# A change to a kernel

A Trainium2 kernel in raw Bass. Each change is traced through the code before it is run; then its result is given, and at the end why.

## The inputs

The reference program's inputs, by name, type and shape:

~~~text
L0_attn_a_x: float32 [2, 1024, 256]
L0_attn_a_Wq: float32 [256, 256]
L0_attn_a_Wk: float32 [256, 64]
L0_attn_a_Wv: float32 [256, 64]
L0_attn_a_Wo: float32 [256, 256]
L0_attn_a_b_out: float32 [256]
L0_attn_b_W_in: float32 [768, 256]
L0_attn_b_b_in: float32 [768]
L0_attn_b_W_out: float32 [256, 256]
L0_attn_b_b_out: float32 [256]
L0_ffn_Wr: float32 [256, 4]
L0_ffn_br: float32 [4]
L0_ffn_Wg: float32 [4, 256, 1024]
L0_ffn_Wu: float32 [4, 256, 1024]
L0_ffn_Wd: float32 [4, 1024, 256]
L1_attn_a_Wq: float32 [256, 256]
L1_attn_a_bq: float32 [256]
L1_attn_a_Wk: float32 [256, 256]
L1_attn_a_bk: float32 [256]
L1_attn_a_Wv: float32 [256, 256]
L1_attn_a_bv: float32 [256]
L1_attn_a_Wo: float32 [256, 256]
L1_attn_a_bo: float32 [256]
L1_attn_b_Wq: float32 [256, 256]
L1_attn_b_bq: float32 [256]
L1_attn_b_Wk: float32 [64, 256]
L1_attn_b_bk: float32 [64]
L1_attn_b_Wv: float32 [64, 256]
L1_attn_b_bv: float32 [64]
L1_attn_b_Wo: float32 [256, 256]
L1_attn_b_bo: float32 [256]
L1_ffn_gate_w: float32 [256, 8]
L1_ffn_w_gate: float32 [8, 256, 176]
L1_ffn_w_up: float32 [8, 256, 176]
L1_ffn_w_down: float32 [8, 176, 256]
L1_ffn_sw_gate: float32 [256, 352]
L1_ffn_sw_up: float32 [256, 352]
L1_ffn_sw_down: float32 [352, 256]
~~~

## The kernel

This version passes the check below. Parts that the changes do not touch are left out, as marked.

~~~python
from contextlib import ExitStack
import concourse.bass as bass
from concourse import mybir
ALU = mybir.AluOpType
ACT = mybir.ActivationFunctionType
AX_X = mybir.AxisListType.X
F32 = mybir.dt.float32
BF16 = mybir.dt.bfloat16
U32 = mybir.dt.uint32
P = 128
D = 256
FT = D // P
NB, SEQ = 2, 1024
NTOK = NB * SEQ
NT = NTOK // P
BT = SEQ // P
NG = NT // 4
# ... lines 18 to 20 left out
GQ = 4
QK_COLS = D + D // GQ
NEG = -1e30
COLS = [(half, j) for half in range(2) for j in range(4 * half + 4)]
STEPS = [(i, j, c) for c, (half, j) in enumerate(COLS) for i in range(max(j, 4 * half), 4 * half + 4)]
LAST_STEP = [max(s for s, step in enumerate(STEPS) if step[2] == c) for c in range(len(COLS))]
MAX_STEPS = [(0, i, h) for i in range(4) for h in (0, 2)] + [(1, i, h) for i in range(4, 8) for h in range(GQ)]
# ... lines 28 to 33 stand in the diff
    def __init__(self, max_at, turn_max1, turn_out1, turn_out0, turn_max0, values_at, acc_out1, acc_out0, own_at=()):
        self.max_at, self.own_at = max_at, own_at
        self.turn_max1, self.turn_out1, self.turn_out0, self.turn_max0 = turn_max1, turn_out1, turn_out0, turn_max0
        self.values_at, self.acc_out1, self.acc_out0 = values_at, acc_out1, acc_out0
    def maxima(self, s):
        return [k for k, at in enumerate(self.max_at) if at == s]
# ... lines 40 to 56 left out
class Core:
    def __init__(self, nc, ctx):
# ... lines 59 to 61 left out
        self.yt = self.sb("y_t", [P, FT, NTOK], F32)
        self.cx_pad = self.sb("ctx", [P, NT * D + D], F32)
        self.cx = self.cx_pad[:, 0:NT * D]
        self.stats = self.sb("ln_stats", [P, NT, 6], F32)
        self.mv = self.sb("ln_mv", [P, NT, 2], F32)
        self.rstd = self.sb("ln_rstd", [P, NT], F32)
        self.vareps = self.sb("ln_vareps", [P, NT], F32)
        self.mhalf = self.sb("minus_half", [P, NT], F32)
# ... lines 70 to 75 stand in the diff
        self.sorted = nc.dram_tensor("sorted_rows", [L1_TILES * P, D], F32, kind="Internal").ap()
        self.results = nc.dram_tensor("result_rows", [L1_TILES * P, D], F32, kind="Internal").ap()
        self.zeros_out = self.sem("zeros_out")
    def sb(self, name, shape, dt):
        return self.ctx.enter_context(self.nc.sbuf_tensor(name, shape, dt))
    def sem(self, name):
        return self.ctx.enter_context(self.nc.semaphore(name))
# ... lines 83 to 87 left out
    def __init__(self, region, at=0):
        self.region, self.at = region, at
    def take(self, free, dt=F32, parts=P):
        n = 1
        for f in free:
            n *= f
        words = n if dt == F32 else (n + 1) // 2
        v = self.region[0:parts, self.at:self.at + words]
        self.at += words
        assert self.at <= self.region.shape[1], self.at
        if dt != F32:
            v = v.bitcast(dt)
        if len(free) == 2:
            v = v.rearrange("p (a b) -> p a b", a=free[0])
        if len(free) == 3:
            v = v.rearrange("p (a b c) -> p a b c", a=free[0], b=free[1])
        return v
# ... lines 105 to 109 left out
        self.sem, self.base = sem, base
    def at(self, n):
        return n + self.base if self.base else n
# ... lines 113 to 125 left out
    def scalar(self, act): pass
    def tensor(self, pe): pass
    def vector(self, dve): pass
class Start(Stage):
    def __init__(self, c, x, identf, identb):
        self.c, self.x_dram, self.identf, self.identb = c, x, identf, identb
# ... lines 132 to 137 stand in the diff
        x = self.x_dram.rearrange("b (t p) d -> p (b t) d", p=P)
        for g in range(NG):
            sp.dma_start(c.x[:, 4 * g:4 * g + 4, :], x[:, 4 * g:4 * g + 4, :]).then_inc(self.x_in[g], 16)
        sp.dma_start(c.identf[:, :], self.identf).then_inc(self.const_in, 16)
        sp.dma_start(c.identb[:, :], self.identb).then_inc(self.const_in, 16)
# ... lines 143 to 147 left out
    def gpsimd(self, pool):
        c = self.c
        pool.memset(c.mhalf[:, :], -0.5).then_inc(self.consts, 1)
        pool.memset(c.half[:, :], 0.5).then_inc(self.consts, 1)
        pool.memset(self.zeros, 0.0).then_inc(self.consts, 1)
# ... lines 153 to 160 stand in the diff
        self.stat = c.shared_sem("ln_stat")
        self.aggr = c.shared_sem("ln_aggr")
        self.veps = c.shared_sem("ln_veps")
        self.rstd = c.shared_sem("ln_rstd")
        self.norm = c.shared_sem("ln_norm")
        self.turned = c.shared_sem("ln_turned")
        self.yt0 = c.shared_sem("ln_yt0")
        self.yt1 = c.shared_sem("ln_yt1")
    def ready(self, eng, g):
        eng.wait_ge(self.yt0, NG * self.k + g + 1)
        eng.wait_ge(self.yt1, NG * self.k + g + 1)
    def normed(self, eng, t):
        eng.wait_ge(self.norm, NT * self.k + t + 1)
    def vector(self, dve):
# ... lines 175 to 181 left out
        def normalize(g):
            dve.wait_ge(self.rstd, NG * k + g + 1)
            for t in range(4 * g, 4 * g + 4):
                dve.tensor_scalar(c.yn[:, t, :], c.x[:, t, :], c.mv[:, t, 0:1], c.rstd[:, t:t + 1],
                                  ALU.subtract, ALU.mult).then_inc(self.norm, 1)
        def copies(g):
            dve.wait_ge(self.turned, FT * (NG * k + g + 1))
            dve.tensor_copy(c.yt[:, 1, 512 * g:512 * g + 512], c.bank[5 + 2 * (g % 2)][:, :]).then_inc(self.yt1, 1)
# ... lines 190 to 210 left out
    def tensor(self, pe):
        c, k = self.c, self.k
        for g in range(NG):
            self.normed(pe, 4 * g + 3)
            for f in range(FT):
# ... lines 216 to 220 left out
                mm.then_inc(self.turned, 1)
    def scalar(self, act):
        c, k = self.c, self.k
        for g in range(NG):
            act.wait_ge(self.turned, FT * (NG * k + g) + 1)
            act.activation(c.yt[:, 0, 512 * g:512 * g + 512], c.bank[4 + 2 * (g % 2)][:, :],
                           ACT.Copy).then_inc(self.yt0, 1)
class Project(Stage):
    def __init__(self, c, k, source, w, before):
        self.c, self.k, self.source, self.w, self.before = c, k, source, w, before
        self.turned = c.shared_sem("project_turned")
        self.ot0 = c.shared_sem("project_ot0")
        self.ot1 = c.shared_sem("project_ot1")
        self.prod = c.shared_sem("project_prod")
        self.added = c.shared_sem("project_added")
    def tensor(self, pe):
        c, k = self.c, self.k
        def turn(g):
            self.before(pe, g)
            for f in range(FT):
                if g >= 2:
                    pe.wait_ge([self.ot0, self.ot1][f], NG * k + g - 1)
                for q in range(4):
                    mm = pe.transpose(c.bank[4 + 2 * (g % 2) + f][:, P * q:P * q + P],
                                      self.source(4 * g + q, f), c.identf[:, :])
                mm.then_inc(self.turned, 1)
        def multiply(g):
            pe.wait_ge(self.ot0, NG * k + g + 1)
            pe.wait_ge(self.ot1, NG * k + g + 1)
            for q in range(4):
                t = 4 * g + q
                if t >= 4:
                    pe.wait_ge(self.added, NT * k + t - 3)
                for f in range(FT):
                    mm = pe.matmul(c.bank[q][:, 0:D], c.yt[:, f, P * t:P * t + P], self.w(t, f),
                                   start=(f == 0), stop=(f == FT - 1))
                mm.then_inc(self.prod, 1)
# ... lines 258 to 262 left out
    def scalar(self, act):
        c, k = self.c, self.k
        for g in range(NG):
            act.wait_ge(self.turned, FT * (NG * k + g) + 1)
            act.activation(c.yt[:, 0, 512 * g:512 * g + 512], c.bank[4 + 2 * (g % 2)][:, :],
                           ACT.Copy).then_inc(self.ot0, 1)
    def copy(self, dve, g):
        c, k = self.c, self.k
        dve.wait_ge(self.turned, FT * (NG * k + g + 1))
        dve.tensor_copy(c.yt[:, 1, 512 * g:512 * g + 512], c.bank[5 + 2 * (g % 2)][:, :]).then_inc(self.ot1, 1)
    def vector(self, dve):
        self.copy(dve, 0)
    def finish_vector(self, dve, g):
# ... lines 276 to 278 left out
        for t in range(4 * g, 4 * g + 4):
            dve.wait_ge(self.prod, NT * k + t + 1)
# ... lines 281 to 284 left out
    def done(self, eng, g):
        eng.wait_ge(self.added, NT * self.k + 4 * g + 4)
class Attention(Stage):
    def __init__(self, c, name, ln, hd, w, wo, tables, bias, bias_out, mask_q, identb, side_loads, late_loads):
        self.c, self.ln, self.hd = c, ln, hd
        self.nkv = D // GQ // hd
        self.units = NB * self.nkv
        self.scale = float(hd) ** -0.5
# ... lines 293 to 295 left out
        self.terms = [(a, b) for a in range(3) for b in range(3) if a + b <= 2]
        self.krows = len(self.terms) * hd
        self.srows = self.krows + 3
        self.max_at = 64 if self.srows <= 64 else 0
        self.copies = (0, 64) if self.max_at else (0,)
        assert self.srows <= P
        nc = c.nc
        self.q_dram = nc.dram_tensor(name + "_q", [3, NB * D, SEQ], BF16, kind="Internal").ap()
        self.k_dram = nc.dram_tensor(name + "_k", [3, NB * D // GQ, SEQ], BF16, kind="Internal").ap()
# ... lines 305 to 311 left out
        self.kp = [r.take([SEQ], BF16) for _ in range(SLOTS)]
# ... lines 313 to 318 left out
        yn, yt = Carve(c.yn.rearrange("p t d -> p (t d)")), Carve(c.yt[:, 0, :])
        self.qp_words = [at.take([GQ * SEQ // 2]) for at in (yn, yn, yt)]
        self.qp = [words.bitcast(BF16).rearrange("p (h t) -> p h t", h=GQ) for words in self.qp_words]
        both = r.at
        self.w = r.take([FT, 3 * P])
        self.cos = r.take([BT, hd])
        self.sin = r.take([BT, hd])
        self.bias = r.take([3 * P])
        cx = Carve(c.cx)
# ... lines 328 to 335 stand in the diff
        self.p = [r.take([GQ, 4, P]) for _ in range(P_RING)]
# ... lines 337 to 361 stand in the diff
        with eng.Fori(0, rounds) as k:
            for i in range(1, SLOTS + 1):
                unit(k * SLOTS + i, i % SLOTS, left=ahead)
        for u in range(1 + rounds * SLOTS, self.units):
            unit(u, u % SLOTS, left=self.units - 1 - u)
# ... lines 367 to 406 left out
    def in_ring(self, eng, item):
        eng.wait_ge(self.ring.sem, self.ring.at(item + 1))
    def out_of_ring(self, eng, item):
        eng.wait_ge(self.ring_done.sem, self.ring_done.at(item + 1))
    def sync(self, sp):
        d, hd = self.dram, self.hd
        for dst, src in ((self.w, d["w"].rearrange("(f p) n -> p f n", p=P)),
# ... lines 414 to 416 left out
            sp.dma_start(dst, src).then_inc(self.w_in.sem, 16)
        for dst, src in ((self.wo, d["wo"].rearrange("(f p) n -> p f n", p=P)),
                         (self.bias_out, d["bias_out"].partition_broadcast(P)),
                         (self.mq, d["mq"])):
            sp.dma_start(dst, src).then_inc(self.wo_in.sem, 16)
# ... lines 422 to 439 stand in the diff
                         self.mrows[half][0:3 * GQ, :]).then_inc(self.m_in[half].sem, 16)
        for n in range(3 * NG):
            g, f = divmod(n, 3)
            b, at = divmod(512 * g, SEQ)
            rows = P if f < FT else QK_COLS - D
            if f < FT:
                dst = self.q_dram[:, b * D + P * f:b * D + P * f + P, at:at + 512]
            else:
                dst = self.k_dram[:, b * rows:b * rows + rows, at:at + 512]
# ... lines 449 to 465 stand in the diff
            if left > 1:
                self.in_ring(sp, self.ring_max(u + 1, 0))
                load(u + 2, (slot + 2) % SLOTS)
            if left:
                load_max(u + 1, 0, (slot + 1) % SLOTS)
            if isinstance(u, int) and self.side_loads:
                self.side_loads.pop(0)(sp)
        self.every_unit(sp, unit, ahead=2)
# ... lines 474 to 477 left out
    def gpsimd(self, pool):
        c, hd = self.c, self.hd
        self.ln.ready(pool, NG - 1)
        pads = [(parts, 0.0) for parts in self.mparts]
        for slot in range(SLOTS):
# ... lines 483 to 488 left out
        for n, (rows, value) in enumerate(pads):
            if n == 2 + self.slot_pads * 2:
                pool.wait_ge(self.prod.sem, self.prod.at(NT))
            if n:
                pool.wait_ge(self.pads.sem, self.pads.at(n))
            pool.memset(rows, value).then_inc(self.pads.sem, 1)
        pool.wait_ge(self.pads.sem, self.pads.at(len(pads)))
        pool.wait_ge(self.wo_in.sem, self.wo_in.at(16 * (5 if self.max_at else 3)))
# ... lines 497 to 500 left out
        def copy_v(u, slot):
            pool.tensor_copy(self.vp[slot][:, :, 0:hd],
                             v_flat[:, bass.ds(u * (BT * hd), BT * hd)].rearrange("p (b d) -> p b d", d=hd))\
                .then_inc(self.vp_in.sem, 1)
        def split_max(u, half):
            neg, rest = self.mneg[half], self.mrest[half]
            part = [self.mparts[half][:, :, GQ * i:GQ * i + GQ] for i in range(3)]
            done = u * 8 + 4 * half
# ... lines 509 to 512 left out
            pool.tensor_copy(part[0], neg).then_inc(self.m_neg.sem, 1)
            pool.wait_ge(self.m_neg.sem, self.m_neg.at(done + 1))
            pool.tensor_tensor(rest, neg, part[0], ALU.subtract).then_inc(self.m_neg.sem, 1)
            pool.wait_ge(self.m_neg.sem, self.m_neg.at(done + 2))
            pool.nop(nofuse=True)
            pool.tensor_copy(part[1], rest).then_inc(self.m_neg.sem, 1)
            pool.wait_ge(self.m_neg.sem, self.m_neg.at(done + 3))
            pool.tensor_tensor(part[2], rest, part[1], ALU.subtract).then_inc(self.m_neg.sem, 1)
            pool.wait_ge(self.m_neg.sem, self.m_neg.at(done + 4))
        def unit(u, slot, left):
            first = isinstance(u, int) and u == 0
# ... lines 524 to 540 left out
        pool.wait_ge(self.v_done.sem, self.v_done.at(NT))
        pool.wait_ge(self.pads.sem, self.pads.at(2 + self.slot_pads * SLOTS))
# ... lines 543 to 545 left out
    def vector(self, dve):
        c, hd = self.c, self.hd
        heads = QK_COLS // hd
        by_head = lambda z: z.rearrange("p (n d) -> p n d", d=hd)
        dve.wait_ge(self.w_in.sem, self.w_in.at(64))
        if hd != 8:
            dve.tensor_tensor(self.cos, self.cos, self.sin, ALU.add).then_inc(self.rotm.sem, 1)
        def rotate(t):
            bt = t % BT
            z = by_head(c.bank[t % 4][:, 0:QK_COLS])
            zv = by_head(c.bank[t % 4][:, QK_COLS:3 * P])
            a, b, out = self.rot[t % 2], self.rotb[t % 2], by_head(self.qk[t % 4])
            aa, bb = by_head(a), by_head(b)
            cos = over(self.cos[:, bt, :], 1, heads)
            v = self.v[:, (t // BT) * self.nkv:(t // BT + 1) * self.nkv, bt, :]
            dve.wait_ge(self.prod.sem, self.prod.at(t + 1))
            if t >= 4:
                dve.wait_ge(self.turned.sem, self.turned.at(3 * (t // 4)))
            if t >= 2:
                dve.wait_ge(self.qk_done.sem, self.qk_done.at(t - 1))
            if hd == 8:
                h = hd // 2
                dve.tensor_tensor(aa, z, cos, ALU.mult).then_inc(self.rotm.sem, 1)
                dve.tensor_tensor(bb[:, :, 0:h], z[:, :, h:hd], over(self.sin[:, bt, 0:h], 1, heads),
                                  ALU.mult).then_inc(self.rotm.sem, 1)
                dve.tensor_tensor(bb[:, :, h:hd], z[:, :, 0:h], over(self.sin[:, bt, h:hd], 1, heads),
                                  ALU.mult).then_inc(self.rotm.sem, 1)
                dve.tensor_copy(v, zv).then_inc(self.v_done.sem, 1)
                dve.wait_ge(self.rotm.sem, self.rotm.at(3 * t + 3))
                dve.tensor_tensor(out, aa, bb, ALU.add).then_inc(self.qk_done.sem, 1)
            else:
                dve.tensor_tensor(aa, z, by_head(self.bias[:, 0:QK_COLS]), ALU.add).then_inc(self.rotm.sem, 1)
# ... lines 578 to 606 stand in the diff
            bank = self.ring_bank(u, k)
            both = c.psum[:, bank:bank + 2, :]
            if half == 0:
                src, dst = both[:, :, 0:n], self.mneg[0][:, i, h:h + 2]
            else:
                src, dst = both.rearrange("p a b -> p (a b)")[:, 0:n], self.mneg[1][:, i - 4, h:h + 1]
# ... lines 613 to 615 left out
            dve.tensor_reduce(dst, src, AX_X, ALU.max, negate=True).then_inc(self.ring_done.sem, 1)
# ... lines 617 to 623 left out
        def normalize(u, half):
            z = c.bank[self.turn_out_bank(u, half)].rearrange("p (i h e) -> p i h e", i=4, e=32)
            at = u * (GQ * hd) + (u // self.nkv) * (BT * D - D) + 4 * half * D
            dst = c.cx_pad[:, bass.ds(at, 4 * D)].rearrange("p (i n) -> p i n", i=4)[:, :, 0:GQ * hd]
            self.in_ring(dve, self.ring_turn_out(u, half))
            dve.reciprocal(self.rden[half], z[:, :, :, hd]).then_inc(self.den.sem, 1)
            dve.wait_ge(self.den.sem, self.den.at(u * 2 + half + 1))
            dve.tensor_tensor(dst.rearrange("p i (h d) -> p i h d", d=hd), z[:, :, :, 0:hd],
                              over(self.rden[half], 3, hd), ALU.mult).then_inc(self.ring_done.sem, 1)
# ... lines 633 to 654 left out
            maximum(0, k)
        self.each_unit(unit)
        normalize(self.units - 1, 1)
# ... lines 658 to 682 stand in the diff
                self.in_ring(act, self.ring_turn_out(u - 1, half))
            act.activation(self.acc[half], c.bank[ACC_BANK][:, :], ACT.Copy).then_inc(self.acc_out.sem, 1)
        def unit(u, slot, left):
            first = isinstance(u, int) and u == 0
            for s, (i, j, col) in enumerate(STEPS):
                act.wait_ge(self.st.sem, self.st.at(u * len(STEPS) + s + 1))
                if not (first and col < P_RING):
                    act.wait_ge(self.pv.sem, self.pv.at(u * len(COLS) + (col + 1 - P_RING)))
                act.activation(self.p[col % P_RING][:, :, i % 4, :],
                               c.bank[ST_BANKS[s % 3]].rearrange("p (h t) -> p h t", h=GQ), ACT.Exp,
                               scale=self.scale).then_inc(self.exp.sem, 1)
                if s == self.order.acc_out1 and not first:
                    acc_out(u - 1, 1)
                if s == self.order.acc_out0:
                    acc_out(u, 0)
        self.each_unit(unit)
        acc_out(self.units - 1, 1)
# ... lines 700 to 730 stand in the diff
        def max_scores(u, k, slot):
# ... lines 732 to 739 stand in the diff
            for b in range(2):
                bank = c.bank[self.ring_bank(u, k) + b]
                head = h + b if half == 0 else h
                q = qp[lo_row:hi_row, head, P * i:P * i + P]
# ... lines 744 to 746 left out
                mm = pe.matmul(bank[:, 0:n], q, kp[lo_row:hi_row, lo:lo + n], start=True, stop=not diag,
                               skip_group_check=True)
                if diag and self.max_at:
                    pe.matmul(bank[:, n - P:n], self.ident_low[64:P], self.mq_low[64:P], start=False, stop=False,
                              skip_group_check=True)
                    mm = pe.matmul(bank[:, n - 64:n], c.identb[64:P, :], self.mq[64:P, 64:P], start=False, stop=True,
                                   skip_group_check=True)
                elif diag:
                    mm = pe.matmul(bank[:, n - P:n], c.identb[:, :], self.mq, start=False, stop=True,
                                   skip_group_check=True)
            mm.then_inc(self.ring.sem, 1)
        def turn_max(u, half):
# ... lines 759 to 763 left out
            mm.then_inc(self.ring.sem, 1)
        def turn_out(u, half):
            pe.wait_ge(self.acc_out.sem, self.acc_out.at(u * 2 + half + 1))
            self.out_of_ring(pe, self.ring_turn_out(u, half) - 2)
            for i in range(4):
                mm = pe.transpose(c.bank[self.turn_out_bank(u, half)][:, P * i:P * i + P],
                                  self.acc[half][:, P * i:P * i + P], c.identf[:, :])
# ... lines 771 to 776 stand in the diff
            if not (first and s < 3):
                pe.wait_ge(self.exp.sem, self.exp.at(u * len(STEPS) + (s - 2)))
            bank = c.bank[ST_BANKS[s % 3]]
            mm = pe.matmul(bank[:, :], self.kp[slot][0:self.srows, P * j:P * j + P],
                           self.qp[slot][0:self.srows, :, P * i:P * i + P],
                           start=True, stop=True)
            mm.then_inc(self.st.sem, 1)
        def values(u, col, slot, first):
            half, j = COLS[col]
            if col == 0:
                pe.wait_ge(self.vp_in.sem, self.vp_in.at(u + 1))
# ... lines 788 to 797 left out
        def unit(u, slot, left):
            first = u == 0
            order = self.first_order if first else self.order
            for s in range(len(STEPS)):
# ... lines 802 to 817 left out
                for late, col in order.values(s):
                    if not late:
                        values(u, col, slot, first)
                    elif not first:
                        values(u - 1, col, (slot - 1) % SLOTS, False)
        for k in range(8):
            max_scores(0, k, 0)
# ... lines 825 to 831 stand in the diff
                values(self.units - 1, col, (self.units - 1) % SLOTS, False)
        turn_out(self.units - 1, 1)
    def source(self, t, f):
        return self.c.cx[:, D * t + P * f:D * t + P * f + P]
# ... lines 836 to 838 left out
class Routing(Stage):
    def __init__(self, c, kind, ln, experts, top, w, bias, const, carve, **more):
        self.c, self.ln, self.e, self.top, self.dram_w, self.dram_b = c, ln, experts, top, w, bias
# ... lines 842 to 877 left out
    def sync(self, sp):
        sp.dma_start(self.w, self.dram_w.rearrange("(f p) e -> p f e", p=P)).then_inc(self.w_in.sem, 16)
        if self.dram_b is not None:
            sp.dma_start(self.b, self.dram_b.partition_broadcast(P)).then_inc(self.w_in.sem, 16)
        q = self.const
        for dst, src in ((self.lower, q["lower"]), (self.ones, q["ones"]),
                         (self.edges, q["edges"].partition_broadcast(P)),
                         (self.numbers, q["numbers"][0:self.tiles].partition_broadcast(P))):
            sp.dma_start(dst, src).then_inc(self.const_in.sem, 16)
    def w_loaded(self, eng):
        eng.wait_ge(self.w_in.sem, self.w_in.at(32 if self.dram_b is not None else 16))
# ... lines 889 to 904 left out
    def scalar(self, act):
        act.wait_ge(self.prod.sem, self.prod.at(1))
        act.activation(self.logits, self.c.bank[2][:, :], ACT.Copy).then_inc(self.logits_set.sem, 1)
        act.wait_ge(self.shifted.sem, self.shifted.at(1))
        act.activation(self.pr, self.z, ACT.Exp).then_inc(self.exp.sem, 1)
# ... lines 910 to 949 left out
    def count_before(self, pe):
        e, before = self.e, self.c.bank[3]
        pe.wait_ge(self.const_in.sem, self.const_in.at(64))
        pe.wait_ge(self.hits.sem, self.hits.at(1))
        pe.matmul(before[:, 0:NT * e], self.lower, self.hitb.rearrange("p t e -> p (t e)"), start=True, stop=False,
                  skip_group_check=True)
        pe.matmul(before[:, NT * e:NT * e + e], self.ones, self.hitb[:, NT - 1, :], start=False, stop=False,
                  skip_group_check=True)
# ... lines 958 to 964 left out
        before = self.c.bank[3][:, 0:e * (NT + 1)].rearrange("p (t e) -> p t e", e=e)
# ... lines 966 to 1006 left out
        for k, done in enumerate(self.added):
# ... lines 1008 to 1011 left out
    def done(self, eng, g):
# ... lines 1013 to 1015 left out
class Routed(Routing):
# ... lines 1017 to 1032 left out
        self.yt = r.take([FT, P])
# ... lines 1034 to 1042 left out
    def sync(self, sp):
# ... lines 1044 to 1046 left out
        def load(k):
            sp.dma_start(self.y, c.sorted[bass.ds(k * P, P), :]).then_inc(self.y_in.sem, 16)
# ... lines 1049 to 1119 left out
    def scalar(self, act):
        super().scalar(act)
        c = self.c
        def out(k, first):
            act.wait_ge(self.down.sem, self.down.at(k + 1))
            if not first:
                act.wait_ge(self.o_out.sem, self.o_out.at(16 * k))
            act.activation(self.o, c.bank[7][:, 0:D], ACT.Copy).then_inc(self.o_set.sem, 1)
        def step(k, first, last):
            for half in range(2):
                act.wait_ge(self.gprod.sem, self.gprod.at(2 * k + half + 1))
                act.activation(self.g[:, 512 * half:512 * half + 512], c.bank[half][:, :], ACT.Silu)\
                    .then_inc(self.silu.sem, 1)
            if not first:
                out(k - 1, isinstance(k, int) and k == 1)
            act.wait_ge(self.h_turned.sem, self.h_turned.at(2 * k + 1))
            act.activation(self.ht[:, 0:4, :].rearrange("p j t -> p (j t)"), c.bank[4][:, :], ACT.Copy)\
                .then_inc(self.ht0.sem, 1)
        step(0, True, False)
        step(1, False, False)
        with act.Fori(2, self.tiles - 1) as k:
            step(k, False, False)
        step(self.tiles - 1, False, True)
        out(self.tiles - 1, False)
# ... lines 1144 to 1164 left out
class TopTwo(Routing):
# ... lines 1166 to 1183 left out
        take = lambda free: [r.take(free) for _ in range(RING)]
        self.y, self.yt, self.g, self.h = take([D]), take([FT, P]), take([self.hidden]), take([2 * P])
# ... lines 1186 to 1204 left out
    def sync(self, sp):
# ... lines 1206 to 1208 left out
        def load(j, k):
            sp.dma_start(self.y[j], c.sorted[bass.ds(k * P, P), :]).then_inc(self.y_in[j].sem, 16)
# ... lines 1211 to 1229 left out
        for slot in self.o_out:
# ... lines 1231 to 1239 left out
    def tensor(self, pe):
# ... lines 1241 to 1255 left out
        def shared_down(n):
# ... lines 1257 to 1261 left out
            for q in range(4):
                mm = pe.matmul(c.bank[4 + q // 2][:, D * (q % 2):D * (q % 2) + D], self.sh[n % 3][0:m, P * q:P * q + P],
                               w.sd[0:m, j, :], start=(j == 0 and q % 2 == 0), stop=(j == w.shared_tiles - 1),
                               skip_group_check=True)
# ... lines 1266 to 1312 left out
    def scalar(self, act):
        super().scalar(act)
        c, w = self.c, self.weights
        def shared_silu(n):
            m = w.rows(n % w.shared_tiles)
            act.wait_ge(self.s_prod.sem, self.s_prod.at(n + 1))
            if n >= 2:
                act.wait_ge(self.s_mul.sem, self.s_mul.at(n - 1))
            act.activation(self.sg[n % 2][0:m, :], c.bank[6 * (n % 2)][0:m, :], ACT.Silu).then_inc(self.s_silu.sem, 1)
        def silu(i, j, k):
            act.wait_ge(self.gu.sem, self.gu.at(k + 1))
            act.activation(self.g[j], self.gu_bank[j][:, 0:self.hidden], ACT.Silu).then_inc(self.silu.sem, 1)
        def out(i, j, k):
            act.wait_ge(self.down.sem, self.down.at(k + 1))
            if not (isinstance(i, int) and i == 0):
                act.wait_ge(self.o_out[j].sem, self.o_out[j].at(16 * i))
            act.activation(self.o[j], self.o_bank, ACT.Copy).then_inc(self.o_set.sem, 1)
        def step(i, j, k, left):
            if left >= 1:
                silu(*self.later(i, j, 1))
            if not (isinstance(k, int) and k == 0):
                out(*self.later(i, j, -1))
        m = w.shared_tiles
        for n in range(2 * m):
            shared_silu(n)
        silu(0, 0, 0)
        self.every_tile(act, step)
        out(self.tiles // RING - 1, RING - 1, self.tiles - 1)
        for n in range(2 * m, 4 * m):
            shared_silu(n)
# ... lines 1343 to 1384 left out
class KeyedSum(Stage):
    def __init__(self, c, name, ln, w, bias, cos, sin, wo, bias_out):
        self.c, self.ln = c, ln
# ... lines 1388 to 1409 left out
        for dst, src in ((self.w, w.rearrange("(f p) n -> p f n", p=P)), (self.bias, bias.partition_broadcast(P)),
                         (self.cos, cos.rearrange("(t p) n -> p t n", p=P)),
                         (self.sin, sin.rearrange("(t p) n -> p t n", p=P)),
                         (self.wo, wo.rearrange("(f p) n -> p f n", p=P)),
                         (self.bias_out, bias_out.partition_broadcast(P))):
# ... lines 1415 to 1461 left out
    def scalar(self, act):
        c = self.c
        self.ln.ready(act, NG - 1)
        for t in range(NT):
            act.wait_ge(self.rot, 2 * t + 2)
            if t:
                act.wait_ge(self.square, t)
            act.activation(c.bank[6][:, 0:D], self.k[:, t, :], ACT.Square,
                           accum_out=self.ss[:, t:t + 1]).then_inc(self.square, 1)
    def vector(self, dve):
        c = self.c
        dve.wait_ge(self.w_in, 96)
        cx = c.cx[:, :].rearrange("p (t d) -> p t d", d=D)
# ... lines 1475 to 1527 left out
        self.c, self.ln = c, ln
# ... lines 1529 to 1554 left out
        for dst, src in ((self.wq, wq.rearrange("(f p) n -> p f n", p=P)),
                         (self.wkv, wkv.rearrange("(f p) n -> p f n", p=P)),
                         (self.wo, wo.rearrange("(f p) n -> p f n", p=P)), (self.bq, bq),
                         (self.bkv, bkv.partition_broadcast(P)), (self.bo, bo.partition_broadcast(P)),
                         (self.decay, decay), (self.block, block), (self.member, member)):
# ... lines 1560 to 1606 left out
    def scalar(self, act):
        c = self.c
        act.wait_ge(self.w_in, self.W_IN)
        for g in range(NG):
            for o in range(FT):
                act.wait_ge(self.qprod, FT * g + o + 1)
                act.activation(self.qt[:, o, 512 * g:512 * g + 512], c.bank[o][:, :], ACT.Relu,
                               bias=self.bq[:, o:o + 1]).then_inc(self.q_done, 1)
# ... lines 1615 to 1664 left out
        for load in self.loads():
# ... lines 1666 to 1674 left out
class SharedWeights(Stage):
    def __init__(self, c, name, wgu, wd, sg, su, sd):
        self.ln = None
# ... lines 1678 to 1690 left out
    def rows(self, j):
        return min(P, self.shared - P * j)
    def sync(self, sp):
# ... lines 1694 to 1697 left out
        rest = self.hidden - P
        by_expert = lambda v: v.rearrange("p (e d) -> p e d", d=D)
        for dst, src in ((self.sg, sg.rearrange("(f p) n -> p f n", p=P)), (self.su, su.rearrange("(f p) n -> p f n", p=P)),
                         (self.sd[:, 0:full, :], sd[0:full * P, :].rearrange("(j p) n -> p j n", p=P)),
                         (self.sd[0:self.shared - full * P, full, :], sd[full * P:, :]),
                         (self.wgu, wgu.rearrange("(f p) n -> p f n", p=P)),
                         (by_expert(self.wd0), wd[:, 0:P, :].rearrange("e p d -> p e d")),
                         (by_expert(self.wd1)[0:rest], wd[:, P:, :].rearrange("e p d -> p e d"))):
# ... lines 1706 to 1717 left out
        self.c, self.out, self.before, self.out_done = c, out, before, c.sem("out_done")
# ... lines 1719 to 1730 left out
def build(nc, t, out):
    with ExitStack() as ctx:
# ... lines 1733 to 1751 left out
        def attention(name, hd, w, wo, tables, bias, bias_out, side_loads=(), late_loads=()):
# ... lines 1753 to 1797 left out
        def _(sp):
# ... lines 1799 to 1801 left out
        def _(pool):
# ... lines 1803 to 1805 left out
        def _(act):
# ... lines 1807 to 1809 left out
        def _(pe):
# ... lines 1811 to 1813 left out
        def _(dve):
# ... lines 1815 to 1881 left out
~~~

## The check

Each version is built for the chip and then run in the instruction-level simulator with its race detector on. The run must end, and the outputs must be finite and agree with the reference within bounds. A version can fail by a data race, a semaphore race, a deadlock, NaN or inf, wrong values, a read of memory that it has not written, or a refusal by the build. The simulator fills memory that was never written with NaN and refuses most reads of bytes that still belong to an earlier tile.

## Change 1, to the kernel above

~~~diff
--- before.py
+++ after.py
@@ -28,6 +28,7 @@
 SLOTS = 3
 ST_BANKS, ACC_BANK = (4, 5, 7), 6
 P_RING = 4
+PARTS = 5
 P_AT = 16384
 RING_UNIT = len(MAX_STEPS) + 4
 class Order:
@@ -70,6 +71,7 @@
         self.half = self.sb("plus_half", [P, NT], F32)
         self.identf = self.sb("identf", [P, P], F32)
         self.identb = self.sb("identb", [P, P], BF16)
+        self.minus = self.sb("minus_identb", [P, P], BF16)
         self.region = {"w": self.sb("region_w", [P, 24576], F32), "a": self.sb("region_a", [P, 11450], F32)}
         self.psum = ctx.enter_context(nc.psum_tensor("psum", [P, 8, 512], F32))
         self.bank = [self.psum[:, i, :] for i in range(8)]
@@ -132,6 +134,7 @@
         self.x_in = [c.sem(f"x_in{g}") for g in range(NG)]
         self.const_in = c.sem("const_in")
         self.consts = c.sem("consts_set")
+        self.minus_set = c.sem("minus_set")
         self.zeros = c.cx_pad[:, NT * D:NT * D + D]
     def sync(self, sp):
         c = self.c
@@ -153,8 +156,12 @@
         pool.wait_ge(self.consts, 3)
     def finish_vector(self, dve, g):
         dve.wait_ge(self.x_in[g], 16)
+    def scalar(self, act):
+        act.wait_ge(self.const_in, 32)
+        act.activation(self.c.minus[:, :], self.c.identb[:, :], ACT.Copy, scale=-1.0).then_inc(self.minus_set, 1)
     def tensor(self, pe):
         pe.wait_ge(self.const_in, 32)
+        pe.wait_ge(self.minus_set, 1)
 class LayerNorm(Stage):
     def __init__(self, c, k, before):
         self.c, self.k, self.before = c, k, before
@@ -328,8 +335,7 @@
         self.rot = [cx.take([QK_COLS]) for _ in range(2)]
         self.rotb = [cx.take([QK_COLS]) for _ in range(2)]
         self.qk = [cx.take([QK_COLS]) for _ in range(4)]
-        self.rest = [cx.take([512]) for _ in range(2)]
-        self.parts = [r.take([3, 512], BF16) for _ in range(3)]
+        self.parts = [at.take([3, 512], BF16) for at in (r, r, r, cx, cx)]
         r = Carve(c.region["a"], both)
         self.acc = [r.take([512]) for _ in range(2)]
         r = Carve(c.region["w"], P_AT)
@@ -337,25 +343,24 @@
         u = self.units
         self.ring_at = self.ring_places()
         self.slot_pads = 3 if self.max_at else 5
-        (self.w_in, self.wo_in, self.q_in, self.k_in, self.prod, self.rotm, self.qk_done, self.v_done,
-         self.turned, self.part1, self.rest_done, self.part2, self.part3, self.parts_out0, self.parts_out1, self.parts_out2,
+        (self.w_in, self.wo_in, self.q_in0, self.k_in0, self.q_in1, self.k_in1, self.prod, self.rotm, self.qk_done, self.v_done,
+         self.turned, self.part1, self.less1, self.part2, self.less2, self.part3, *self.parts_out,
          self.pads, self.vp_in, self.ring, self.ring_done, self.m_neg, self.m_in0, self.m_in1,
          self.st, self.exp, self.masked, self.pv, self.acc_out, self.den, self.biased) = \
             self.count(c, "attn", w_in=64, wo_in=16 * (5 if self.max_at else 3),
-            q_in=16 * len(self.terms) * len(self.copies) * u, k_in=48 * len(self.copies) * u, prod=NT, rotm=3 * NT if hd == 8 else NT + 1,
-            qk_done=NT, v_done=NT, turned=3 * NG, part1=3 * NG, rest_done=3 * NG, part2=3 * NG, part3=3 * NG,
-            parts_out0=16 * NG, parts_out1=16 * NG, parts_out2=16 * NG, pads=2 + self.slot_pads * SLOTS, vp_in=u, ring=RING_UNIT * u,
+            q_in0=16 * len(self.terms) * u * len(self.copies[1:]), k_in0=48 * u * len(self.copies[1:]),
+            q_in1=16 * len(self.terms) * u, k_in1=48 * u, prod=NT, rotm=3 * NT if hd == 8 else NT + 1,
+            qk_done=NT, v_done=NT, turned=3 * NG, part1=3 * NG, less1=3 * NG, part2=3 * NG,
+            less2=3 * NG, part3=3 * NG, **{f"parts_out{i}": 16 * self.stores(3 * NG, i) for i in range(PARTS)}, pads=2 + self.slot_pads * SLOTS, vp_in=u, ring=RING_UNIT * u,
             ring_done=RING_UNIT * u, m_neg=8 * u, m_in0=16 * u, m_in1=16 * u,
             st=len(STEPS) * u, exp=len(STEPS) * u, masked=BT * u, pv=len(COLS) * u, acc_out=2 * u, den=2 * u,
             biased=NT)
-        self.parts_out = [self.parts_out0, self.parts_out1, self.parts_out2]
         self.m_in = [self.m_in0, self.m_in1]
-    def all_parts_out(self, eng):
-        for s in self.parts_out:
-            eng.wait_ge(s.sem, s.at(16 * NG))
-    def first_parts_out(self, eng):
-        for s in self.parts_out:
-            eng.wait_ge(s.sem, s.at(16 * NG // NB))
+    def stores(self, n, i):
+        return len(range(i, n, PARTS))
+    def parts_stored(self, eng, n):
+        for i, s in enumerate(self.parts_out):
+            eng.wait_ge(s.sem, s.at(16 * self.stores(n, i)))
     def every_unit(self, eng, unit, ahead=1):
         unit(0, 0, left=self.units - 1)
         rounds = (self.units - 1 - ahead) // SLOTS
@@ -422,18 +427,20 @@
         if self.max_at:
             sp.dma_start(self.mq_low[64:P], d["mq"][0:64, :]).then_inc(self.wo_in.sem, 16)
             sp.dma_start(self.ident_low[64:P], d["identb"][0:64, :]).then_inc(self.wo_in.sem, 16)
+        def load_copy(u, slot, at):
+            q_in, k_in = (self.q_in1, self.k_in1) if at == self.max_at else (self.q_in0, self.k_in0)
+            row = at
+            for a in range(3):
+                n = sum(1 for term in self.terms if term[0] == a)
+                q = self.q_dram[a, bass.ds(u * (GQ * hd), GQ * hd), :].rearrange("(h d) t -> d h t", d=hd)
+                for m in range(n):
+                    sp.dma_start(self.qp[slot][row + hd * m:row + hd * m + hd, :, :], q).then_inc(q_in.sem, 16)
+                sp.dma_start(self.kp[slot][row:row + hd * n, :], self.k_dram[0:n, bass.ds(u * hd, hd), :])\
+                    .then_inc(k_in.sem, 16)
+                row += hd * n
         def load(u, slot):
-            for at in self.copies:
-                row = at
-                for a in range(3):
-                    n = sum(1 for term in self.terms if term[0] == a)
-                    q = self.q_dram[a, bass.ds(u * (GQ * hd), GQ * hd), :].rearrange("(h d) t -> d h t", d=hd)
-                    for m in range(n):
-                        sp.dma_start(self.qp[slot][row + hd * m:row + hd * m + hd, :, :], q)\
-                            .then_inc(self.q_in.sem, 16)
-                    sp.dma_start(self.kp[slot][row:row + hd * n, :], self.k_dram[0:n, bass.ds(u * hd, hd), :])\
-                        .then_inc(self.k_in.sem, 16)
-                    row += hd * n
+            for at in reversed(self.copies):
+                load_copy(u, slot, at)
         def load_max(u, half, slot):
             self.out_of_ring(sp, self.ring_turn_max(u, half))
             sp.dma_start(self.qp[slot][self.krows:self.srows, :, 512 * half:512 * half + 512],
@@ -449,17 +456,20 @@
             sp.wait_ge(self.part1.sem, self.part1.at(n + 1))
             sp.wait_ge(self.part2.sem, self.part2.at(n + 1))
             sp.wait_ge(self.part3.sem, self.part3.at(n + 1))
-            sp.dma_start(dst.rearrange("a f t -> f a t"), self.parts[n % 3][0:rows, :, :])\
-                .then_inc(self.parts_out[n % 3].sem, 16)
+            sp.dma_start(dst.rearrange("a f t -> f a t"), self.parts[n % PARTS][0:rows, :, :])\
+                .then_inc(self.parts_out[n % PARTS].sem, 16)
             if n == 3 * NG // NB - 1:
-                self.first_parts_out(sp)
+                self.parts_stored(sp, n + 1)
                 sp.wait_ge(self.pads.sem, self.pads.at(2 + self.slot_pads * 2))
-                load(0, 0)
-        sp.wait_ge(self.q_in.sem, self.q_in.at(16 * len(self.terms) * len(self.copies)))
-        sp.wait_ge(self.k_in.sem, self.k_in.at(48 * len(self.copies)))
+                load_copy(0, 0, self.max_at)
+            if n == 3 * NG // NB + 2 and self.max_at:
+                load_copy(0, 0, 0)
+        for q_in, k_in in ((self.q_in0, self.k_in0), (self.q_in1, self.k_in1))[0 if self.max_at else 1:]:
+            sp.wait_ge(q_in.sem, q_in.at(16 * len(self.terms)))
+            sp.wait_ge(k_in.sem, k_in.at(48))
         load(1, 1)
         load_max(0, 0, 0)
-        self.all_parts_out(sp)
+        self.parts_stored(sp, 3 * NG)
         sp.wait_ge(self.pads.sem, self.pads.at(2 + self.slot_pads * SLOTS))
         def unit(u, slot, left):
             load_max(u, 1, slot)
@@ -578,29 +588,8 @@
                 dve.tensor_tensor(v, zv, by_head(self.bias[:, QK_COLS:3 * P]), ALU.add).then_inc(self.v_done.sem, 1)
                 dve.wait_ge(self.rotm.sem, self.rotm.at(t + 2))
                 dve.tensor_tensor(out, aa, cos, ALU.mult).then_inc(self.qk_done.sem, 1)
-        def of(n):
-            rows = P if n % 3 < FT else QK_COLS - D
-            return c.bank[4 + n % 4][0:rows, :], self.parts[n % 3][0:rows], self.rest[n % 2][0:rows]
-        def cut_first(n):
-            z, parts, rest = of(n)
-            dve.wait_ge(self.part1.sem, self.part1.at(n + 1))
-            if n >= 2:
-                dve.wait_ge(self.part3.sem, self.part3.at(n - 1))
-            dve.tensor_tensor(rest, z, parts[:, 0, :], ALU.subtract).then_inc(self.rest_done.sem, 1)
-        def cut_second(n):
-            z, parts, rest = of(n)
-            dve.wait_ge(self.part2.sem, self.part2.at(n + 1))
-            dve.tensor_tensor(parts[:, 2, :], rest, parts[:, 1, :], ALU.subtract).then_inc(self.part3.sem, 1)
-        for g in range(NG + 1):
-            if g < NG:
-                for t in range(4 * g, 4 * g + 4):
-                    rotate(t)
-            if g:
-                for i in range(4):
-                    if i < 3:
-                        cut_first(3 * (g - 1) + i)
-                    if i:
-                        cut_second(3 * (g - 1) + i - 1)
+        for t in range(NT):
+            rotate(t)
         def maximum(u, k):
             half, i, h = MAX_STEPS[k]
             n = (i + 1) * P
@@ -658,25 +647,39 @@
         dve.wait_ge(self.biased.sem, self.biased.at(NT))
     def scalar(self, act):
         c = self.c
-        def first(n):
+        def part(n, i, ready, done):
             rows = P if n % 3 < FT else QK_COLS - D
-            act.wait_ge(self.turned.sem, self.turned.at(n + 1))
-            if n >= 3:
-                act.wait_ge(self.parts_out[n % 3].sem, self.parts_out[n % 3].at(16 * (n // 3)))
-            act.activation(self.parts[n % 3][0:rows, 0, :], c.bank[4 + n % 4][0:rows, :], ACT.Copy)\
-                .then_inc(self.part1.sem, 1)
-        def second(n):
-            rows = P if n % 3 < FT else QK_COLS - D
-            act.wait_ge(self.rest_done.sem, self.rest_done.at(n + 1))
-            act.activation(self.parts[n % 3][0:rows, 1, :], self.rest[n % 2][0:rows], ACT.Copy)\
-                .then_inc(self.part2.sem, 1)
-        for g in range(NG):
-            for i in range(4):
-                if i < 3:
-                    first(3 * g + i)
-                if i:
-                    second(3 * g + i - 1)
-        self.all_parts_out(act)
+            act.wait_ge(ready.sem, ready.at(n + 1))
+            if i == 0 and n >= PARTS:
+                stored = self.parts_out[n % PARTS]
+                act.wait_ge(stored.sem, stored.at(16 * (n // PARTS)))
+            act.activation(self.parts[n % PARTS][0:rows, i, :], c.bank[4 + n % 4][0:rows, :], ACT.Copy)\
+                .then_inc(done.sem, 1)
+        def part1(n):
+            part(n, 0, self.turned, self.part1)
+        def part2(n):
+            part(n, 1, self.less1, self.part2)
+        def part3(n):
+            part(n, 2, self.less2, self.part3)
+        for g in range(NG + 1):
+            n = 3 * (g - 1)
+            for q in range(4):
+                if g > 1 and q == 0:
+                    part3(n - 1)
+                if g and q == 0:
+                    part1(n)
+                    part1(n + 1)
+                if g and q == 1:
+                    part1(n + 2)
+                    part2(n)
+                if g and q == 2:
+                    part2(n + 1)
+                    part3(n)
+                if g and q == 3:
+                    part2(n + 2)
+                    part3(n + 1)
+        part3(3 * NG - 1)
+        self.parts_stored(act, 3 * NG)
         def acc_out(u, half):
             act.wait_ge(self.pv.sem, self.pv.at(u * len(COLS) + (len(COLS) if half else 4)))
             if u:
@@ -700,31 +703,57 @@
     def tensor(self, pe):
         c, hd = self.c, self.hd
         pe.wait_ge(self.w_in.sem, self.w_in.at(64))
-        def turn(g):
+        def multiply(t):
+            if t % 4 == 0:
+                self.ln.ready(pe, t // 4)
+            if t >= 4:
+                pe.wait_ge(self.rotm.sem, self.rotm.at(3 * (t - 3) if hd == 8 else t - 2))
+                pe.wait_ge(self.v_done.sem, self.v_done.at(t - 3))
+            for f in range(FT):
+                mm = pe.matmul(c.bank[t % 4][:, 0:3 * P], c.yt[:, f, P * t:P * t + P], self.w[:, f, :],
+                               start=(f == 0), stop=(f == FT - 1))
+            mm.then_inc(self.prod.sem, 1)
+        def turn(n):
+            g, f = divmod(n, 3)
+            rows = P if f < FT else QK_COLS - D
             pe.wait_ge(self.qk_done.sem, self.qk_done.at(4 * g + 4))
-            self.ln.ready(pe, NG - 1)
-            for f in range(3):
-                n = 3 * g + f
-                rows = P if f < FT else QK_COLS - D
-                if n >= 4:
-                    pe.wait_ge(self.rest_done.sem, self.rest_done.at(n - 3))
-                for q in range(4):
-                    mm = pe.transpose(c.bank[4 + n % 4][0:rows, P * q:P * q + P],
-                                      self.qk[q][:, P * f:P * f + rows], c.identf[:, :])
-                mm.then_inc(self.turned.sem, 1)
-        for g in range(NG):
-            self.ln.ready(pe, g)
-            for t in range(4 * g, 4 * g + 4):
-                if t >= 4:
-                    pe.wait_ge(self.rotm.sem, self.rotm.at(3 * (t - 3) if hd == 8 else t - 2))
-                    pe.wait_ge(self.v_done.sem, self.v_done.at(t - 3))
-                for f in range(FT):
-                    mm = pe.matmul(c.bank[t % 4][:, 0:3 * P], c.yt[:, f, P * t:P * t + P], self.w[:, f, :],
-                                   start=(f == 0), stop=(f == FT - 1))
-                mm.then_inc(self.prod.sem, 1)
-            if g:
-                turn(g - 1)
-        turn(NG - 1)
+            if n < 4:
+                self.ln.ready(pe, NG - 1)
+            else:
+                pe.wait_ge(self.part3.sem, self.part3.at(n - 3))
+            for q in range(4):
+                mm = pe.matmul(c.bank[4 + n % 4][0:rows, P * q:P * q + P], self.qk[q][:, P * f:P * f + rows],
+                               c.identf[:, :], start=(q == 0), stop=False, is_transpose=True, skip_group_check=True)
+            mm.then_inc(self.turned.sem, 1)
+        def less(n, i, part, done):
+            rows = P if n % 3 < FT else QK_COLS - D
+            pe.wait_ge(part.sem, part.at(n + 1))
+            pe.matmul(c.bank[4 + n % 4][0:rows, :], c.minus[0:rows, 0:rows], self.parts[n % PARTS][0:rows, i, :],
+                      start=False, stop=(i == 1), skip_group_check=True).then_inc(done.sem, 1)
+        def less1(n):
+            less(n, 0, self.part1, self.less1)
+        def less2(n):
+            less(n, 1, self.part2, self.less2)
+        for g in range(NG + 1):
+            n = 3 * (g - 1)
+            for q in range(4):
+                if g < NG:
+                    multiply(4 * g + q)
+                if g > 1 and q == 0:
+                    less2(n - 1)
+                if g and q == 0:
+                    turn(n)
+                    turn(n + 1)
+                if g and q == 1:
+                    turn(n + 2)
+                    less1(n)
+                if g and q == 2:
+                    less1(n + 1)
+                    less2(n)
+                if g and q == 3:
+                    less1(n + 2)
+                    less2(n + 1)
+        less2(3 * NG - 1)
         pe.wait_ge(self.v_done.sem, self.v_done.at(NT))
         pe.wait_ge(self.rotm.sem, self.rotm.at(3 * NT if hd == 8 else NT + 1))
         pe.wait_ge(self.wo_in.sem, self.wo_in.at(16 * (5 if self.max_at else 3)))
@@ -732,8 +761,8 @@
             half, i, h = MAX_STEPS[k]
             qp, kp = self.qp[slot], self.kp[slot]
             if k == 0:
-                pe.wait_ge(self.q_in.sem, self.q_in.at((u + 1) * (16 * len(self.terms) * len(self.copies))))
-                pe.wait_ge(self.k_in.sem, self.k_in.at((u + 1) * (48 * len(self.copies))))
+                pe.wait_ge(self.q_in1.sem, self.q_in1.at((u + 1) * (16 * len(self.terms))))
+                pe.wait_ge(self.k_in1.sem, self.k_in1.at((u + 1) * 48))
             if not (isinstance(u, int) and u == 0 and k < 2):
                 self.out_of_ring(pe, self.ring_max(u, k) - 2)
             lo_row, hi_row = self.max_at, self.max_at + self.krows
@@ -771,6 +800,9 @@
             mm.then_inc(self.ring.sem, 1)
         def scores(u, s, slot, first):
             i, j, col = STEPS[s]
+            if s == 0 and self.max_at:
+                pe.wait_ge(self.q_in0.sem, self.q_in0.at((u + 1) * (16 * len(self.terms))))
+                pe.wait_ge(self.k_in0.sem, self.k_in0.at((u + 1) * 48))
             if s == 0 or s == 10:
                 rows_in = self.m_in[0 if s == 0 else 1]
                 pe.wait_ge(rows_in.sem, rows_in.at((u + 1) * 16))
@@ -825,7 +857,7 @@
         turn_max(0, 0)
         for k in range(8, 12):
             max_scores(0, k, 0)
-        pe.wait_ge(self.rest_done.sem, self.rest_done.at(3 * NG))
+        pe.wait_ge(self.part3.sem, self.part3.at(3 * NG))
         self.each_unit(unit)
         for col, at in enumerate(self.order.values_at):
             if at >= len(STEPS):
~~~

### Trace

1. Hunks in order.
- `PARTS = 5`: ring length of `parts`.
- `self.minus`: new SBUF [128,128] BF16, 256 bytes per partition.
- `minus_set`: new semaphore; `Start.scalar` writes `c.minus`, `Start.tensor` waits on it.
- `self.rest` goes; `parts` becomes three tiles in `r` and two in `cx`.
- Semaphore list: `q_in`/`k_in` split into `q_in0, k_in0, q_in1, k_in1`; `rest_done` replaced by `less1, less2`; `parts_out` becomes five. `stores`, `parts_stored` replace the two waiting helpers.
- SP: `load_copy` per row copy, `load` over `reversed(self.copies)`; stores use `n % PARTS`; unit 0's copies load at n = 5 and n = 8.
- DVE: cuts removed, only `rotate` stays.
- ACT: `part1/2/3` read banks 4 to 7.
- PE: `multiply`, `turn`, `less1/2` interleaved, accumulating in banks 4 to 7.
- `max_scores` waits on `q_in1/k_in1`; `scores` at s == 0 waits on `q_in0/k_in0`; `part3` replaces `rest_done` before the units.

2. `minus`. ACT waits `const_in` 32 (two loads of 16 each), writes, increments; PE waits `minus_set` 1. An ACTIVATE Copy with an immediate scale on SBUF BF16 is legal. First PE reads come after the wait in program order.

3. Space in `cx`: 4096 words. `rot` 640, `rotb` 640, `qk` 1280 give 2560; two `parts` of (1536+1)//2 = 768 words give 1536. The total is 4096, which the assert `self.at <= self.region.shape[1]` admits. The last tile ends below the `zeros` words at 4096.

4. Unpacking. Before the star there are 16 targets, `w_in` to `part3`, and the keywords run in that same order. The star takes `parts_out0..4`; then 14 names `pads` to `biased` match 14 keywords. For `max_at` 0, `q_in0` has count 0; how `count` treats that is in lines left out.

5. PSUM accumulation. Is z minus part1 right in the bank? `turn` uses `start=(q == 0)` on fp32 transposes: the first clears the bank's bits for the rows' quadrants, the other three find clear bits and overwrite their columns. The Trainium skill's PSUM page says an fp32 transpose sets the bits, unlike 2-byte ones, so `less` with `start=False` adds. For f = 2, rows = 64, two whole quadrants, and `minus[0:64, 0:64]` matches `parts[0:64]`. Output is 512 columns, one bank. The operands are sound.

6. Bank order. `less1(n)` waits part1 n+1, `part2(n)` waits less1 n+1, `less2(n)` waits part2, `part3(n)` waits less2, and `turn(n)` for n >= 4 waits `part3` at n-3, meaning part3(n-4) is done on the same bank. No PE write meets an ACT read in one bank. n < 4 waits `ln.ready(pe, NG - 1)`, covering the LN copies out of banks 4 to 7.

7. Does the interleaving lock up? PE g=1: multiply(4), turn(0), turn(1) (qk_done 4), multiply(5), turn(2), less1(0), multiply(6), less1(1), less2(0), multiply(7), less1(2), less2(1). ACT: part1(0), part1(1), part1(2), part2(0), part2(1), part3(0), part2(2), part3(1). Every wait names something earlier. g=2: multiply(8) needs rotate(4), which needs turned 3, already issued; turn(4) needs part3 1, turn(5) needs part3 2, both reached. g=4 has no multiply; less2(11) and part3(11) close it. part1(5) waits slot 0 at 16, store 0, which needs only part3(0). part1(10) waits slot 0 at 32, store 5; SP issues that without a wait on part1(10). The chain advances.

8. Reuse of `parts`. part1(n+5) waits the store, which waited part3(n), which followed less2(n), so PE reads are finished too. `stores(6, 0)` = 2, others 1; `stores(12, i)` = 3, 3, 2, 2, 2. Each slot's next store follows ACT's wait on the previous, so these counts are unambiguous. `normalize` writes `cx` only after `acc_out`, which follows `parts_stored(act, 3 * NG)`.

9. DRAM. Unit 0's loads come after `parts_stored(sp, 6)`, covering n = 0..5, which is batch 0. load(1,1) is in batch 0 too, since the 6·hd + 3 <= 128 assert allows hd 8 or 16, giving 8 or 4 units per batch. load(2) comes after all stores.

10. Split load semaphores, hd = 8: srows = 51, `max_at` = 64, copies (0, 64). Each unit adds 6·16 = 96 to each `q_in` and 48 to each `k_in`. Rows 64 and up are counted on `q_in1`, rows 0 and up on `q_in0`. `max_scores(u, 0)` waits `q_in1` at 96(u+1); `scores(u, 0)` waits `q_in0` at 96(u+1). Rows read match those semaphores. Does every wait have just one set of increments that can satisfy it?
- Unit 0: SP waits both pairs at 96 and 48 before `load(1, 1)`. Clean.
- SP unit(0): `load_max(0, 1, 0)`, then `self.in_ring(sp, self.ring_max(1, 0))`, then `load(2, 2)`. ring_max(1, 0) shows PE passed `q_in1` at 192 and `k_in1` at 96.
- Nothing there shows `q_in0` at 192. The only wait on that value is in `scores(1, 0)`, inside unit 1 on PE, whereas max_scores(1, 0) runs for unit 1 ahead of it, as the prologue's `max_scores(0, k, 0)` before `each_unit` and SP's look-ahead show.
- So load(1)'s copy-0 transfers, issued after its copy-64 ones, can still be in flight when load(2)'s copy-0 transfers start to add to `q_in0`.

11. Could queue order save it? All come from SP. The DMA page says completion is not FIFO per issuing engine, and that two DMAs in flight on one semaphore can satisfy a wait with the later one's early increments. Hence `scores(1, 0)` at 192 can pass with load(1) partly landed and load(2) filling the count; `k_in0` at 96 likewise. Before the change one `q_in` counted both copies, and max_scores(u+1, 0) waited for all of them before load(u+2): that ordering went with the split. `load_max` waits only on `ring_done`; `m_in` waits concern mrows. In a middle trip, u = 4: load(6) follows ring_max(5, 0), PE has waited `q_in0` only to 480 (unit 4), and load(5)'s 96 stay unwaited. The same gap repeats.

12. For hd 16 one copy exists, on `q_in1`, waited as before; no fault there. The hd == 8 branches show that the other width is meant to run.

13. Weighing: the numerics, bank order, ring and lock-up checks close. The unclosed place is the `q_in0`/`k_in0` wait, which increments of unit u+2's load can meet in place of unit u+1's. It is structural, so a detector should flag it regardless of timing; a data race on `qp`/`kp` rows is its consequence. Forecast: a semaphore race.

Verdict before the run: it fails with a semaphore race (chance of passing: 9 in 100).

### Result

The version failed with a semaphore race.

~~~text
SemaphoreRace: PE (I-7039) waits for semaphore $121 attn_q_in0 >= 192, which can be met by SP (I-152) (incremented it to 112), SP (I-153) (incremented it to 128), SP (I-154) (incremented it to 144), SP (I-156) (incremented it to 160), SP (I-157) (incremented it to 176), SP (I-159) (incremented it to 192) and also by SP (I-181) (incremented it to 208), SP (I-182) (incremented it to 224), SP (I-183) (incremented it to 240), SP (I-185) (incremented it to 256), SP (I-186) (incremented it to 272), SP (I-188) (incremented it to 288): on hardware the wait may pass after either.
~~~

## Trying a fix

Step 10 found it: `attn_q_in0 >= 192` is `scores(1, 0)`; SP I-152 to I-159 are `load(1, 1)`, I-181 to I-188 `load(2, 2)`. SP must see `q_in0` and `k_in0` full for `u + 1` before each `load(u + 2)`, ordering later increments after the counted ones.

~~~diff
--- before.py
+++ after.py
@@ -476,4 +476,7 @@
             if left > 1:
                 self.in_ring(sp, self.ring_max(u + 1, 0))
+                if self.max_at:
+                    sp.wait_ge(self.q_in0.sem, self.q_in0.at((u + 2) * (16 * len(self.terms))))
+                    sp.wait_ge(self.k_in0.sem, self.k_in0.at((u + 2) * 48))
                 load(u + 2, (slot + 2) % SLOTS)
             if left:
~~~

At u = 0 SP waits for 192 and 96, exactly what the loads of units 0 and 1 give, so load(2) cannot fill either count; each later unit repeats this. The loads waited for are already issued and need nothing further from SP, so no lock-up arises. Width 16 skips the waits. The remaining risk is a fault that the first one hid, or the left-out `count` with a total of 0; both look small. Chance of passing: 88 in 100.

The patched version passed the check.

The run confirms that the two added waits close the reported race and that the `Fori` trips do not lock up; the patched version was not run on a chip. The patch cures the fault and keeps the split. It gives up the overlap of load(u+2) with the row-0 copy of load(u+1), an overlap that the version before the change did not have either. The `k_in0` wait mends the twin gap, which no run tested alone.

## Why change 1 failed

The deciding rule is the DMA page's of the Trainium skill: with two DMAs in flight on one semaphore, a wait can pass before the earlier has landed. Before the change one `q_in` and one `k_in` counted both copies, so the ring wait on SP implied that both had landed. A chip could be harmed: PE may read partly landed `qp` or `kp` rows.

The trace in hindsight. The forecast was right. Step 10 decided it, and step 11 gave the completion rule. The 96, 48 and 192 of step 10 and the 480 of step 11 recount correctly.

Step 10's order of `max_scores(1, 0)` ahead of `scores(1, 0)` leaned partly on left-out PE lines; the message bears out that nothing orders load(2) after the wait. Step 4's question about a count of 0 for `q_in0` rested on left-out lines. The patched version leaves the PSUM accumulation, bank order, `parts` ring and interleaving of steps 5 to 8 as they are and passes the check, so those steps are borne out for the simulator only.

To carry over. When one DMA semaphore is split in two, find every place that used the old wait, even indirectly through another engine's progress, as proof that all earlier loads had landed. Where a wait counts the earlier loads of one half, check that the next load on that half is ordered after that wait, on whichever engine it stands, or after the loads that it counts.
